# A change to a kernel

A Trainium2 kernel in raw Bass. Each change is traced through the code before it is run; then its result is given, and at the end why.

## The inputs

The reference program's inputs, by name, type and shape:

~~~text
L0_attn_u: float32 [4, 1024, 256]
L0_attn_in_proj_w: float32 [1288, 256]
L0_attn_conv_w: float32 [768, 1, 4]
L0_attn_conv_b: float32 [768]
L0_attn_dt_bias: float32 [8]
L0_attn_A_log: float32 [3, 8]
L0_attn_D: float32 [8]
L0_attn_norm_w: float32 [512]
L0_attn_out_proj_w: float32 [256, 512]
L0_ffn_gate_w: float32 [8, 256]
L0_ffn_gate_b: float32 [8]
L0_ffn_w1: float32 [8, 256, 352]
L0_ffn_b1: float32 [8, 352]
L0_ffn_w3: float32 [8, 256, 352]
L0_ffn_b3: float32 [8, 352]
L0_ffn_w2: float32 [8, 352, 256]
L0_ffn_b2: float32 [8, 256]
L0_ffn_sw1: float32 [256, 352]
L0_ffn_sb1: float32 [352]
L0_ffn_sw3: float32 [256, 352]
L0_ffn_sb3: float32 [352]
L0_ffn_sw2: float32 [352, 256]
L0_ffn_sb2: float32 [256]
~~~

## The kernel

This version passes the check below. Parts that the changes do not touch are left out, as marked.

~~~python
from contextlib import ExitStack
import concourse.bass as bass
from concourse import mybir
F32 = mybir.dt.float32
F32R = mybir.dt.float32r
I32 = mybir.dt.int32
ALU = mybir.AluOpType
ACT = mybir.ActivationFunctionType
AX = mybir.AxisListType
P = 128
PASSES = ((0, 0), (0, 1), (1, 0))
EPS = 1e-5
# ... lines 13 to 18 left out
def mixer(nc, uT, u, w_in, conv_w, conv_b, rows, norm_w, w_out, x1_dram, xg):
    D, TOK = uT.shape
    KT = D // P
    T = 512
    CH = T // P
    SEQ = 1024
    NBLK = TOK // T
    NSEQ = TOK // SEQ
    H, HD = 8, 64
    DI = H * HD
    CT = (DI + 2 * P) // P
# ... lines 30 to 34 left out
    assert SEQ == 2 * T and CH * H == 32
    with ExitStack() as ctx:
        def sb(name, shape, dt=F32):
            return ctx.enter_context(nc.sbuf_tensor(name, shape, dt))
        def bank(name, cols=512):
            return ctx.enter_context(nc.psum_tensor(name, [P, cols], F32))
        def sem(name):
            return ctx.enter_context(nc.semaphore(name))
        win = sb("win", [P, KT, COLS])
        win_hi = sb("win_hi", [P, KT, DTC], F32R)
        win_lo = sb("win_lo", [P, KT, DTC], F32R)
# ... lines 46 to 48 left out
        cw = sb("cw", [P, CT, TAPS])
        cb = sb("cb", [P, CT])
# ... lines 51 to 56 left out
        after = sb("after", [P, P])
        ones = sb("ones", [P, P])
        ident = sb("ident", [P, P])
# ... lines 60 to 62 left out
        ut = [sb(f"ut{i}", [P, KT, T]) for i in range(2)]
        u_hi = [sb(f"u_hi{i}", [P, KT, T], F32R) for i in range(2)]
        u_lo = [sb(f"u_lo{i}", [P, KT, T], F32R) for i in range(2)]
        pre = [sb(f"pre{i}", [P, CT, TAPS - 1 + T]) for i in range(2)]
        xbc = [sb(f"xbc{i}", [P, CT, T]) for i in range(2)]
# ... lines 68 to 97 left out
        own = sb("own", [P, (NBLK + 1) * CH, 2])
# ... lines 99 to 105 left out
        s_w = sem("s_w")
        ut_in = [sem(f"ut_in{i}") for i in range(2)]
# ... lines 108 to 117 left out
        uhi_done = sem("uhi_done")
# ... lines 119 to 160 left out
        uT_v = uT.rearrange("(k p) (b t) -> b p k t", p=P, t=T)
        u_v = u.rearrange("(b c p) d -> b p c d", p=P, c=CH)
        x1_v = x1_dram.rearrange("b (c p) d -> b p c d", p=P)
        own_rows = xg[0:TOK + T]
        xg_v = own_rows.rearrange("(b c p) d -> b p c d", p=P, c=CH)
        NW = 6
        ITEMS = [[["dt", 0], [1, 2]], [[3], [4]], [[5], ["cs"]], [["z0", "z1"], ["z2", "z3"]]]
        ORDER = [x for slot in ITEMS for half in slot for x in half]
        NI = len(ORDER)
        def after_chunk(j):
            return j + HEAD
        def after_block(n):
            return n + HEAD
        SP_OPS = 14
        def softplus(m, i=SP_OPS):
            return m * SP_OPS + i + 1
        def taps(m, tile, i=TAPS - 1):
            return (m * CT + tile) * (TAPS - 1) + i
# ... lines 179 to 189 stand in the diff
            empty = xg[TOK + T:].rearrange("(t h p) d -> h p t d", p=P, h=2)
            for h in range(2):
                sp.dma_start(empty[h], spare[:, h, :].unsqueeze(1).broadcast_to([P, empty.shape[2], D + 2])).then_inc(xg_set, 16)
            def step(s, par, last):
                n = s * 2 + par
                sp.wait_ge(x1_ready, after_block(n - 2))
                sp.dma_start(ur[par][:], u_v[n]).then_inc(ur_in[par], 16)
                if not last:
                    sp.wait_ge(ip_ps, (n + 1) * NI)
                    sp.dma_start(ut[par][:], uT_v[n + 2]).then_inc(ut_in[par], 16)
# ... lines 200 to 202 left out
            with sp.Fori(0, NSEQ - 1) as s:
# ... lines 204 to 207 left out
            sp.wait_ge(x1_ready, after_block(NBLK - 1))
            sp.dma_start(x1_v[NBLK], x1[1][:]).then_inc(x1_out, 16)
            sp.dma_start(xg_v[NBLK][:, :, 0:D], x1[1][:]).then_inc(x1_out, 16)
            sp.wait_ge(x1_out, 32 * (NBLK + 2))
            sp.wait_ge(xg_set, 48)
        @block.gpsimd
        def _(pool):
            for s_, start in ((steps_ready, 2), (xw_ready, 2), (xd_ready, 2), (y_ready, 2), (g_ready, 2),
                              (ulo_done, 2), (rms_ready, 1), (rs_ready, 1)):
                pool.sem_inc(s_, start)
            pool.sem_inc(x1_out, 32)
            pool.sem_inc(ur_in[1], 16)
            for t, value in ((upto, 1.0), (after, 1.0), (ident, 0.0), (ones, 1.0), (c_eps, EPS), (c_inv, 1.0 / DI),
# ... lines 221 to 224 left out
            pool.wait_ge(s_const, NSET)
            nc.gpsimd.affine_select(out=upto[:], in_=upto[:], compare_op=ALU.is_ge, fill=0.0, base=0,
                                    pattern=[[1, P]], channel_multiplier=-1).then_inc(s_const, 1)
            nc.gpsimd.affine_select(out=after[:], in_=after[:], compare_op=ALU.is_ge, fill=0.0, base=-1,
                                    pattern=[[-1, P]], channel_multiplier=1).then_inc(s_const, 1)
            nc.gpsimd.affine_select(out=ident[:], in_=ident[:], compare_op=ALU.not_equal, fill=1.0, base=0,
                                    pattern=[[-1, P]], channel_multiplier=1).then_inc(s_const, 1)
            nc.gpsimd.memset(spare[:], 0.0).then_inc(s_spare, 1)
            nc.gpsimd.memset(own[:, :, 1], 1.0).then_inc(s_spare, 1)
            nc.gpsimd.iota(own[:, :, 0:1].bitcast(I32), [[P, (NBLK + 1) * CH], [1, 1]], 0, 1).then_inc(s_spare, 1)
# ... lines 235 to 241 stand in the diff
                                        ALU.subtract).then_inc(ulo_done, 1)
            def make_steps(c, n, par, k):
                if k == 0:
                    pool.wait_ge(sp_chain, softplus(n))
                pool.wait_ge(seg_ps, after_chunk(c - 1))
                nc.gpsimd.tensor_tensor(
                    steps[:], upto[:].unsqueeze(1).broadcast_to([P, H, P]),
                    la[par][:, k * H:(k + 1) * H].unsqueeze(2).broadcast_to([P, H, P]), ALU.mult).then_inc(steps_ready, 1)
            def heads(t):
                return t[:].rearrange("p (h d) -> p h d", h=H)
# ... lines 252 to 294 left out
            with pool.Fori(0, NSEQ - 1) as s:
# ... lines 296 to 299 left out
            n = NBLK
            pool.wait_ge(ss_ready, after_chunk(n * CH - 1))
            nc.gpsimd.tensor_tensor(rms[:], ss[1][:], c_inv[:], ALU.mult).then_inc(rms_chain, 1)
            pool.wait_ge(rms_chain, n * 2 + 1)
            nc.gpsimd.tensor_tensor(rms[:], rms[:], c_eps[:], ALU.add).then_inc(rms_chain, 1)
            pool.wait_ge(rms_chain, n * 2 + 2)
            nc.gpsimd.tensor_tensor(rms[:], rms[:], c_mhalf[:], ALU.pow).then_inc(rms_ready, 1)
            norm_scale(n)
        @block.scalar
        def _(act):
# ... lines 310 to 324 stand in the diff
                act.wait_ge(ip_ps, m * NI + j + 1)
                if item == "dt":
                    act.wait_ge(sp_chain, softplus(m - 1))
                    nc.scalar.copy(v_raw[:], b[:, 0:CH * H]).then_inc(ip_ev, 1)
                elif item == "cs":
                    nc.scalar.activation(dec[par][:], b[:, 0:3 * CH * H].rearrange("p (a c) -> p a c", a=3),
                                         ACT.Exp).then_inc(ip_ev, 1)
                elif isinstance(item, str):
                    nc.scalar.activation(zs[par][:, int(item[1]), :], b[:], ACT.Silu).then_inc(ip_ev, 1)
                else:
                    if item == 0:
                        if not (isinstance(m, int) and m == 0):
                            act.wait_ge(yo_ps, after_chunk(m * CH - CH - 1))
                    nc.scalar.copy(pre[par][:, item, TAPS - 1:], b[:])
                    nc.scalar.activation(xbc[par][:, item, :], b[:], ACT.Identity, bias=cb[:, item:item + 1],
                                         scale=cw[:, item, TAPS - 1:TAPS]).then_inc(ip_ev, 1)
# ... lines 341 to 346 left out
            def silu(m, par):
                act.wait_ge(taps_done, taps(m, CT - 1))
# ... lines 349 to 353 left out
            def g_high(c):
                act.wait_ge(gt_ps, after_chunk(c))
                act.wait_ge(out_ps, after_chunk(c - 1))
                nc.scalar.copy(g_hi[:].rearrange("p a b -> p (a b)"), yo_bank[:]).then_inc(ghi_done, 1)
            def take_out(c, par, k):
                act.wait_ge(out_ps, after_chunk(c))
                nc.scalar.copy(x1[par][:, k, :], out_bank).then_inc(out_ev, 1)
            def step(s, par, last):
                n = s * 2 + par
                more = not (last and par == 1)
                for k in range(CH):
# ... lines 365 to 369 left out
                    nc.scalar.copy(xs[:], xt_bank[:]).then_inc(xs_ready, 1)
# ... lines 371 to 376 left out
                    for half in range(2):
                        if more:
                            for item in ITEMS[k][half]:
                                evacuate(n + 1, 1 - par, item)
                    if more and k == 1:
                        softplus_ln(n + 1)
                    if k == 2 and not last:
                        split_hi(n + 2, par, s + 1)
                    if k == 1:
                        act.wait_ge(x1_out, 32 * (n + 1))
# ... lines 387 to 399 stand in the diff
                step(s, 1, False)
            step(NSEQ - 1, 0, True)
            step(NSEQ - 1, 1, True)
            c = NBLK * CH
            square(c - 1, 1, CH - 1)
            g_high(c - 1)
            take_out(c - 1, 1, CH - 1)
        @block.vector
        def _(dve):
            for s_, start in ((cbm_ready, 2), (mt_ready, 2), (y1_done, 2), (t2_done, 2), (st_scaled, 2), (st_ready, 2),
                              (glo_done, 1), (dtw_ready, 2), (sp_chain, 1), (res_done, 1), (stat_done, 1), (mv_ready, 1), (x1_ready, 1)):
                dve.sem_inc(s_, start)
            dve.wait_ge(s_w, 16 * NW)
# ... lines 413 to 422 left out
            nc.vector.tensor_tensor(win_lo[:], win[:, :, 0:DTC], win_hi[:].bitcast(F32), ALU.subtract).then_inc(s_setup_v, 1)
            dve.wait_ge(s_setup_a, 3)
            nc.vector.tensor_tensor(wo_lo[:], wo[:], wo_hi[:].bitcast(F32), ALU.subtract).then_inc(s_setup_v, 1)
# ... lines 426 to 431 left out
            def convolve(s, m, par, tile):
                dve.wait_ge(ip_ev, m * NI + ORDER.index(tile) + 1)
                if par == 1:
                    nc.vector.tensor_copy(pre[1][:, tile, 0:TAPS - 1], pre[0][:, tile, T:T + TAPS - 1]).then_inc(halo_done, 1)
                    dve.wait_ge(halo_done, s * CT + tile + 1)
                for tap in range(TAPS - 1):
                    if tap:
                        dve.wait_ge(taps_done, taps(m, tile, tap))
                    nc.vector.scalar_tensor_tensor(out=xbc[par][:, tile, :], in0=pre[par][:, tile, tap:tap + T],
                                                   scalar=cw[:, tile, tap:tap + 1], in1=xbc[par][:, tile, :],
                                                   op0=ALU.mult, op1=ALU.add).then_inc(taps_done, 1)
            def softplus_a(m):
                dve.wait_ge(ip_ev, m * NI + ORDER.index("dt") + 1)
# ... lines 445 to 462 left out
            def softplus_c(m, par):
                dve.wait_ge(sp_ln, after_block(m))
                dve.wait_ge(sp_chain, softplus(m, 9))
                nc.vector.tensor_tensor(v_q[:], v_l[:], v_q[:], ALU.mult).then_inc(sp_chain, 1)
                dve.wait_ge(sp_chain, softplus(m, 10))
                nc.vector.tensor_tensor(v_q[:], v_q[:], v_p[:], ALU.add).then_inc(sp_chain, 1)
                dve.wait_ge(sp_chain, softplus(m, 11))
                nc.vector.scalar_tensor_tensor(out=dt[par][:], in0=v_dt[:], scalar=0.0, in1=v_q[:], op0=ALU.max,
                                               op1=ALU.add).then_inc(sp_chain, 1)
                dve.wait_ge(sp_chain, softplus(m, 12))
                nc.vector.tensor_tensor(by_chunk(la[par]), by_chunk(dt[par]), by_head(negA[:]), ALU.mult).then_inc(sp_chain, 1)
                dve.wait_ge(sp_chain, softplus(m, 13))
                nc.vector.tensor_scalar(la[par][:], la[par][:], LOG_ZERO, None, ALU.max).then_inc(sp_chain, 1)
            def end_weights(m, par):
                dve.wait_ge(ip_ev, m * NI + ORDER.index("cs") + 1)
                nc.vector.tensor_tensor(dtw[par][:], dt[par][:], dec[par][:, 1, :], ALU.mult).then_inc(dtw_ready, 1)
            def g_low(c):
                dve.wait_ge(ghi_done, after_chunk(c))
                nc.vector.tensor_tensor(g_lo[:].rearrange("p a b -> p (a b)"), yo_bank[:],
                                        g_hi[:].rearrange("p a b -> p (a b)").bitcast(F32), ALU.subtract).then_inc(glo_done, 1)
# ... lines 483 to 500 left out
            def normalise(n, par):
                q = 1 - par
                dve.wait_ge(rs_ready, after_block(n - 1))
                for k in range(CH):
                    ins = nc.vector.tensor_scalar(x1[q][:, k, :], x1[q][:, k, :], mv[:, k, 0:1], rs[:, k:k + 1],
                                                  ALU.subtract, ALU.mult)
# ... lines 507 to 511 left out
            def step(s, par, last):
# ... lines 513 to 515 left out
                for k in range(CH):
# ... lines 517 to 541 left out
                    if more:
# ... lines 543 to 546 left out
                        for half in range(2):
                            for item in ITEMS[k][half]:
                                if isinstance(item, int):
                                    convolve(s + par, m, 1 - par, item)
                        if k == 1:
                            softplus_c(m, 1 - par)
                        if k == 2:
                            end_weights(m, 1 - par)
                    if k == 1:
                        residual(s, n, par)
                    if k == 3:
# ... lines 558 to 566 stand in the diff
                step(s, 1, False)
            step(NSEQ - 1, 0, True)
            step(NSEQ - 1, 1, True)
            g_low(NBLK * CH - 1)
            residual(NSEQ, NBLK, 0)
            normalise(NBLK, 0)
        @block.tensor
        def _(pe):
            for s_, start in ((cb_ps, 2), (xt_ps, 2), (seg_ps, 2), (yo_ps, 2), (ds_ps, 2), (yd_ps, 2), (gt_ps, 1), (out_ps, 1)):
                pe.sem_inc(s_, start)
            pe.wait_ge(s_w, 16 * NW)
            pe.wait_ge(s_const, 17)
            pe.wait_ge(s_setup_v, 6)
            PASSES = ((0, 0), (0, 1), (1, 0))
            w_parts = (win_hi, win_lo)
            def project(m, par, item):
                j = ORDER.index(item)
                b = ip_bank[j % 2]
                u_parts = (u_hi[par], u_lo[par])
                if j == 0:
                    pe.wait_ge(ulo_done, after_block(m))
                if not (isinstance(m, int) and m == 0 and j < 2):
                    pe.wait_ge(ip_ev, m * NI + j - 1)
                if item == "dt":
                    for q in range(CH):
                        for k in range(KT):
                            ins = pe.matmul(b[:, q * H:(q + 1) * H], ut[par][:, k, q * P:(q + 1) * P],
                                            win[:, k, DTC:DTC + H], start=(k == 0), stop=(k == KT - 1))
                elif item == "cs":
# ... lines 596 to 598 left out
                else:
                    for k in range(KT):
                        for a, w in PASSES:
                            if isinstance(item, str):
                                q = int(item[1])
                                lhs, rhs = u_parts[a][:, k, q * P:(q + 1) * P], w_parts[w][:, k, 0:DI]
                            else:
                                lhs = w_parts[w][:, k, DI + item * P:DI + (item + 1) * P]
                                rhs = u_parts[a][:, k, :]
                            ins = pe.matmul(b[:], lhs, rhs, start=(k == 0 and a + w == 0), stop=(k == KT - 1 and a == 1))
                ins.then_inc(ip_ps, 1)
            def g_transposes(c):
                pe.wait_ge(g_ready, after_chunk(c))
                for q in range(OT):
                    ins = pe.transpose(yo_bank[:, q * P:(q + 1) * P], gb[:, q * P:(q + 1) * P], ident[:])
                ins.then_inc(gt_ps, 1)
            def out_project(c):
                for k in range(OT):
                    for a, w in PASSES:
# ... lines 618 to 620 left out
            def step(s, par, last):
                n = s * 2 + par
                more = not (last and par == 1)
                for k in range(CH):
# ... lines 625 to 630 left out
                    pe.transpose(cb_bank[:, P:2 * P], xbc[par][:, TB, tok], ident[:]).then_inc(cb_ps, 1)
                    pe.wait_ge(st_ready, after_chunk(c - 1))
                    for q in range(OT):
                        ins = pe.transpose(xt_bank[:, q * P:(q + 1) * P], xbc[par][:, q, tok], ident[:])
# ... lines 635 to 641 left out
                    if more:
                        for item in ITEMS[k][0]:
                            project(n + 1, 1 - par, item)
# ... lines 645 to 654 left out
                    if more:
                        for item in ITEMS[k][1]:
                            project(n + 1, 1 - par, item)
                    out_project(c - 1)
            for item in ORDER:
                project(0, 0, item)
            with pe.Fori(0, NSEQ - 1) as s:
# ... lines 662 to 665 left out
            c = NBLK * CH
# ... lines 667 to 669 left out
def route(nc, x1_dram, gate, rows, picks, wts, w1, w3, w2):
    slot_a, slot_b, w_a, w_b, eid, eid_f = picks
    D, E = gate.shape
    KT = D // P
# ... lines 674 to 676 left out
    TOK = (x1_dram.shape[0] - 1) * 512
    T = 512
    CH = T // P
    NBLK = TOK // T
    NC = TOK // P
    NS = TOK // TILE
    NR = routed_tiles(TOK, E)
# ... lines 684 to 688 left out
    with ExitStack() as ctx:
        def sb(name, shape, dt=F32):
            return ctx.enter_context(nc.sbuf_tensor(name, shape, dt))
        def sem(name):
            return ctx.enter_context(nc.semaphore(name))
        xk = [sb(f"xk{i}", [P, CH, D]) for i in range(XR)]
        gate_f = sb("gate_f", [P, KT, E])
        gate_hi = sb("gate_hi", [P, KT, E], F32R)
        gate_lo = sb("gate_lo", [P, KT, E], F32R)
        gate_b = sb("gate_b", [P, 48])
        ident = sb("r_ident", [P, P])
        lower = sb("r_lower", [P, P])
        ones = sb("r_ones", [P, P])
        before = sb("before", [P, E, E])
        fills = sb("fills", [P, MAXT])
        tile_ids = sb("tile_ids", [P, NR])
        mx, sm, rc, mn, sb_f, wt = (sb("r_" + n, [P, NC]) for n in ("mx", "sm", "rc", "mn", "sb", "wt"))
        sh, es, sc, bi, rank, sel, cum0, cum1, slot, m, in_a, in_b, prod = (
            sb("r_" + n, [P, NC, E]) for n in ("sh", "es", "sc", "bi", "rank", "sel", "cum0", "cum1", "slot", "m", "in_a", "in_b", "prod"))
        parts = sb("r_parts", [P, 8, KT * T // 2], F32R)
        x_hi, x_lo = ([parts[:, i + j:i + j + 2, :].rearrange("p a (k t) -> p (a k t)", k=1).rearrange("p (k t) -> p k t", k=KT)
# ... lines 710 to 727 stand in the diff
        order = [NE - 1] + list(range(NE - 1))
        def rows2(t, e):
            return t[:, e * HT:(e + 1) * HT, :]
        block = ctx.enter_context(nc.Block())
        @block.sync
        def _(sp):
            for dst, src in ((gate_f, gate.rearrange("(k p) e -> p k e", p=P)), (gate_b, rows.partition_broadcast(P))):
                sp.dma_start(dst[:], src).then_inc(s_w, 16)
            def load(b):
                sp.dma_start(xk[b % XR][:], x_v[b + 1]).then_inc(x_in[b % XR], 16)
            for b in range(NBLK):
# ... lines 739 to 747 left out
        def _(pool):
            for t, value in ((ident[:], 0.0), (lower[:], 1.0), (ones[:], 1.0), (before[:], 1.0), (eid[:, 0:NS], E), (eid_f[:, 0:NS], float(E))):
# ... lines 750 to 753 left out
            nc.gpsimd.affine_select(out=ident[:], in_=ident[:], compare_op=ALU.not_equal, fill=1.0, base=0,
# ... lines 755 to 757 left out
            nc.gpsimd.affine_select(out=before[:], in_=before[:], compare_op=ALU.is_ge, fill=0.0, base=-1,
                                    pattern=[[1, E], [-1, E]], channel_multiplier=0).then_inc(s_const, 1)
            for n, e in enumerate(order[:-SPLIT_V]):
                for i in range(2):
                    pool.wait_ge(w_high, 3 * n + i + 1)
                    nc.gpsimd.tensor_tensor(w13_lo[:, i, :, e, :], w13_lo[:, i, :, e, :].bitcast(F32),
                                            w13_hi[:, i, :, e, :].bitcast(F32), ALU.subtract).then_inc(w_low, 1)
                pool.wait_ge(w_high, 3 * n + 3)
                nc.gpsimd.tensor_tensor(rows2(w2_lo, e), rows2(w2_lo, e).bitcast(F32),
                                        rows2(w2_hi, e).bitcast(F32), ALU.subtract).then_inc(w_low, 1)
        @block.scalar
        def _(act):
            act.wait_ge(s_w, 32)
            nc.scalar.copy(gate_hi[:], gate_f[:]).then_inc(s_set_a, 1)
            act.sem_inc(hi_done, 2)
            def high(b, par):
                act.wait_ge(xt_ps, b + 1)
                act.wait_ge(rt_ps, b + 1)
# ... lines 776 to 784 stand in the diff
                act.wait_ge(w_in[e], 48)
                for i in range(2):
                    nc.scalar.copy(w13_hi[:, i, :, e, :], w13_lo[:, i, :, e, :].bitcast(F32)).then_inc(w_high, 1)
                nc.scalar.copy(rows2(w2_hi, e), rows2(w2_lo, e).bitcast(F32)).then_inc(w_high, 1)
        @block.vector
        def _(dve):
            dve.wait_ge(s_set_a, 1)
            nc.vector.tensor_tensor(gate_lo[:], gate_f[:], gate_hi[:].bitcast(F32), ALU.subtract).then_inc(s_set_v, 1)
            dve.sem_inc(lo_done, 2)
            def low(b, par):
                dve.wait_ge(hi_done, b + 3)
# ... lines 796 to 811 stand in the diff
            nc.vector.reciprocal(rc[:], sm[:]).then_inc(chain, 1)
            dve.wait_ge(chain, 4)
            nc.vector.tensor_tensor(sc[:], es[:], over_e(rc), ALU.mult).then_inc(chain, 1)
            dve.wait_ge(chain, 5)
            nc.vector.tensor_tensor(bi[:], sc[:], gate_b[:, 40:48].unsqueeze(1).broadcast_to([P, NC, E]), ALU.add).then_inc(chain, 1)
            dve.wait_ge(chain, 6)
            mine = bi[:].unsqueeze(3).broadcast_to([P, NC, E, E])
            other = bi[:].unsqueeze(2).broadcast_to([P, NC, E, E])
            nc.vector.tensor_tensor(above, other, mine, ALU.is_gt).then_inc(chain, 1)
            nc.vector.tensor_tensor(equal, other, mine, ALU.is_equal).then_inc(chain, 1)
            dve.wait_ge(chain, 8)
            nc.vector.tensor_tensor(equal, equal.bitcast(F32), before[:].unsqueeze(1).broadcast_to([P, NC, E, E]), ALU.mult).then_inc(chain, 1)
# ... lines 824 to 826 left out
            nc.vector.tensor_reduce(rank[:], above.bitcast(F32), AX.X, ALU.add).then_inc(chain, 1)
# ... lines 828 to 834 left out
            for i in range(5):
                a, b = cums[i % 2], cums[1 - i % 2]
                nc.vector.tensor_copy(b[:, 0:step], a[:, 0:step])
                nc.vector.tensor_tensor(b[:, step:], a[:, step:], a[:, 0:NC - step], ALU.add).then_inc(chain, 1)
# ... lines 839 to 841 left out
            assert step == NC
            nc.vector.tensor_tensor(full[:], cum[:, NC - 1].unsqueeze(2).broadcast_to([P, E, MAXT]),
                                    fills[:].unsqueeze(1).broadcast_to([P, E, MAXT]), ALU.is_gt).then_inc(chain, 1)
            nc.vector.tensor_tensor(free[:], cum[:], total, ALU.subtract).then_inc(chain, 1)
            dve.wait_ge(chain, 20)
            nc.vector.tensor_reduce(ntiles[:], full[:], AX.X, ALU.add).then_inc(chain, 1)
            nc.vector.tensor_tensor(prod[:], free[:], pos, ALU.add).then_inc(chain, 1)
            dve.wait_ge(chain, 22)
            nc.vector.tensor_tensor(base_p[:], ntiles[:].unsqueeze(1).broadcast_to([P, E, E]), before[:], ALU.mult).then_inc(chain, 1)
            dve.wait_ge(chain, 23)
            nc.vector.tensor_reduce(base[:], base_p[:], AX.X, ALU.add).then_inc(chain, 1)
            dve.wait_ge(chain, 24)
            nc.vector.scalar_tensor_tensor(out=slot[:], in0=base[:].unsqueeze(1).broadcast_to([P, NC, E]), scalar=float(TILE),
# ... lines 855 to 857 left out
            nc.vector.tensor_tensor(past[:], tile_ids[:].unsqueeze(2).broadcast_to([P, NR, E]),
                                    ends[:].unsqueeze(1).broadcast_to([P, NR, E]), ALU.is_ge).then_inc(chain, 1)
            nc.vector.scalar_tensor_tensor(out=m[:], in0=slot[:], scalar=BIG, in1=sel[:], op0=ALU.subtract, op1=ALU.mult).then_inc(chain, 1)
            dve.wait_ge(chain, 28)
            nc.vector.tensor_reduce(last[:], past[:], AX.X, ALU.add).then_inc(chain, 1)
            nc.vector.tensor_reduce(mn[:], m[:], AX.X, ALU.min).then_inc(chain, 1)
            dve.wait_ge(chain, 30)
            nc.vector.tensor_scalar(eid[:, NS:NS + NR], last[:], float(E - 1), None, ALU.min)
            nc.vector.tensor_scalar(eid_f[:, NS:NS + NR], last[:], float(E - 1), None, ALU.min).then_inc(chain, 1)
            nc.vector.tensor_scalar(slot_a[:], mn[:], BIG + TOK + T, None, ALU.add).then_inc(chain, 1)
            nc.vector.tensor_tensor(in_a[:], m[:], over_e(mn), ALU.is_equal).then_inc(chain, 1)
            dve.wait_ge(chain, 33)
            nc.vector.tensor_tensor(in_b[:], sel[:], in_a[:], ALU.subtract).then_inc(chain, 1)
            nc.vector.tensor_tensor(prod[:], sc[:], in_a[:], ALU.mult).then_inc(chain, 1)
            dve.wait_ge(chain, 35)
            nc.vector.tensor_reduce(w_a[:], prod[:], AX.X, ALU.add).then_inc(chain, 1)
# ... lines 874 to 876 left out
            nc.vector.tensor_reduce(sb_f[:], slot[:], AX.X, ALU.add).then_inc(chain, 1)
            dve.wait_ge(chain, 39)
            nc.vector.tensor_reduce(w_b[:], prod[:], AX.X, ALU.add).then_inc(chain, 1)
            nc.vector.tensor_scalar(slot_b[:], sb_f[:], float(TOK + T), None, ALU.add).then_inc(chain, 1)
            for n in range(NE - SPLIT_V, NE):
                e = order[n]
                for i in range(2):
                    dve.wait_ge(w_high, 3 * n + i + 1)
                    nc.vector.tensor_tensor(w13_lo[:, i, :, e, :], w13_lo[:, i, :, e, :].bitcast(F32),
                                            w13_hi[:, i, :, e, :].bitcast(F32), ALU.subtract).then_inc(w_low, 1)
                dve.wait_ge(w_high, 3 * n + 3)
                nc.vector.tensor_tensor(rows2(w2_lo, e), rows2(w2_lo, e).bitcast(F32),
# ... lines 889 to 894 stand in the diff
            x_parts, gate_parts = (x_hi, x_lo), (gate_hi, gate_lo)
            def transposes(s, j):
                b = s * XR + j
                pe.wait_ge(x_in[j % XR], (s + j // XR + 1) * 16)
                pe.wait_ge(lo_done, b + 1)
                for k in range(KT):
                    for c in range(CH):
                        ins = pe.transpose(xt_bank[j % 2][k][:, c * P:(c + 1) * P], xk[j % XR][:, c, k * P:(k + 1) * P], ident[:])
# ... lines 903 to 915 stand in the diff
                    transposes(s, j + 1)
                    logits(s * XR + j, j % 2)
            s = NBLK // XR - 1
            for j in range(XR):
                if j + 1 < XR:
                    transposes(s, j + 1)
                logits(s * XR + j, j % 2)
            pe.wait_ge(chain, 12)
            flat = sel[:].rearrange("p c e -> p (c e)")
            for i, mask in enumerate((lower, ones)):
                ins = pe.matmul(cnt_bank[:, i].rearrange("p c e -> p (c e)"), mask[:], flat, start=True, stop=True)
            ins.then_inc(cnt_ps, 1)
def experts(nc, wts, picks, xg, acc, biases):
    w13_hi, w13_lo, w2_hi, w2_lo = wts
    slot_a, slot_b, w_a, w_b, eid, eid_f = picks
    KT = w13_hi.shape[2]
# ... lines 932 to 934 left out
    D = w2_hi.shape[2]
    TOK = acc.shape[0] - 512
# ... lines 937 to 945 left out
    with ExitStack() as ctx:
        def sb(name, shape, dt=F32):
            return ctx.enter_context(nc.sbuf_tensor(name, shape, dt))
        def bank(name, cols=512):
            return ctx.enter_context(nc.psum_tensor(name, [P, cols], F32))
        def sem(name):
            return ctx.enter_context(nc.semaphore(name))
        ident = sb("ident2", [P, P])
        xin = [sb(f"xin{i}", [P, HV, D + 2]) for i in range(2)]
        x_hi = [sb(f"x_hi{i}", [P, KT, TILE], F32R) for i in range(2)]
        x_lo = [sb(f"x_lo{i}", [P, KT, TILE], F32R) for i in range(2)]
# ... lines 957 to 992 left out
        def pipeline(eng, prepare, hidden, close, turn):
# ... lines 994 to 997 left out
            with eng.Fori(0, NT // U) as s:
# ... lines 999 to 1013 left out
        block = ctx.enter_context(nc.Block())
        @block.sync
        def _(sp):
# ... lines 1017 to 1026 left out
            with sp.Fori(0, NSTEP - 1) as s:
# ... lines 1028 to 1034 left out
            with sp.Fori(NSTEP, NT // U) as s:
# ... lines 1036 to 1039 left out
        def _(pool):
            pool.sem_inc(gone, HEAD)
            for t, value in ((ident[:], 0.0), (is_hi[:], 1.0), (is_lo[:], 1.0), (bias_f, 0.0), (g[0][:], 0.0), (g[1][:], 0.0)):
# ... lines 1043 to 1045 left out
            nc.gpsimd.affine_select(out=ident[:], in_=ident[:], compare_op=ALU.not_equal, fill=1.0, base=0,
# ... lines 1047 to 1051 left out
            def row_load(s):
                pool.dma_start(xrow[:], xg[bass.ds(s * SG * P + 512, SG * P), :].rearrange("(c p) d -> p c d", p=P)).then_inc(row_in, 16)
            def settle(t):
                pool.wait_ge(added, 16 * HV * (t + 1))
                pool.sem_inc(gone, 1)
            def add(t, j):
# ... lines 1058 to 1060 left out
                pool.sem_inc(passed, 1)
                for h in range(HV):
                    nc.gpsimd.indirect_dma_start(acc, bass.IndirectOffsetOnAxis(dest[j][:, h:h + 1], 0), y_sb[j % 2][:, h, :], None,
                                                 compute_op=ALU.add).then_inc(added, 16)
            def scatter(idx):
                for c in range(SG):
                    nc.gpsimd.indirect_dma_start(xg, bass.IndirectOffsetOnAxis(idx[:, c:c + 1], 0), xrow[:, c, :], None).then_inc(scattered, 16)
            def put(dst, src, s):
                return nc.gpsimd.tensor_copy(dst, src[:, bass.ds(s * SG, SG)])
            pool.wait_ge(s_split, 3)
            def scatter_step(s, first=False, last=False):
                pool.wait_ge(row_in, (s + 1) * 16)
                pool.sem_inc(passed, 1)
# ... lines 1074 to 1077 left out
                pool.sem_inc(passed, 1)
# ... lines 1079 to 1082 left out
                pool.sem_inc(passed, 1)
                put(xrow[:, :, D + 1], w_b, s).then_inc(set_done, 3)
                pool.wait_ge(set_done, 6 * s + 6)
                pool.sem_inc(passed, 1)
# ... lines 1087 to 1097 left out
            with pool.Fori(1, NSTEP - 1) as s:
                scatter_step(s)
            scatter_step(NSTEP - 1, last=True)
            with pool.Fori(NSTEP, NT // U) as s:
# ... lines 1102 to 1107 left out
        def _(act):
            for s_, start in ((xhi_done, HEAD), (h1_out, HEAD * HV), (silu_done, HEAD * HV), (hi_done, HEAD), (y_ready, HEAD)):
                act.sem_inc(s_, start)
            act.wait_ge(s_bias, 32)
            nc.scalar.copy(bias[:], bias_f).then_inc(s_split, 1)
            def x_high(s, j):
# ... lines 1114 to 1116 left out
                nc.scalar.copy(x_hi[j % 2][:], xt_bank[:].rearrange("p (k t) -> p k t", k=KT)).then_inc(xhi_done, 1)
            def silu(s, j):
                t = s * U + j
                for h in range(HV):
                    act.wait_ge(h1_ps, part(t, h))
                    act.wait_ge(ht_ps, after(t - 2))
                    nc.scalar.copy(g[j % 2][:, h, 0:HD], h_bank[h][0][:, 0:HD]).then_inc(h1_out, 1)
# ... lines 1124 to 1133 left out
            def high(s, j):
                t = s * U + j
                act.wait_ge(ht_ps, after(t))
                act.wait_ge(y_ps, after(t - 1))
                nc.scalar.copy(h_hi[:], ht_bank[:, 0:HT * TILE].rearrange("p (i t) -> p i t", i=HT)).then_inc(hi_done, 1)
            pipeline(act, x_high, silu, weigh, high)
        @block.vector
        def _(dve):
            for s_, start in ((xlo_done, HEAD), (g_done, HEAD * HV), (lo_done, HEAD)):
                dve.sem_inc(s_, start)
            dve.wait_ge(s_const, NCONST)
            dve.wait_ge(s_split, 1)
            nc.vector.tensor_tensor(bias_f, bias_f, bias[:].bitcast(F32), ALU.subtract).then_inc(s_split, 1)
# ... lines 1147 to 1152 left out
            def x_low(s, j):
                t = s * U + j
                dve.wait_ge(xhi_done, after(t))
                nc.vector.tensor_tensor(x_lo[j % 2][:], xt_bank[:].rearrange("p (k t) -> p k t", k=KT),
                                        x_hi[j % 2][:].bitcast(F32), ALU.subtract)
# ... lines 1158 to 1160 left out
                nc.vector.tensor_scalar(pick[j % U][:], eid_f[:, bass.ds(t, 1)].broadcast_to([P, P]), row_no[:, 0:1], None,
# ... lines 1162 to 1168 left out
            def low(s, j):
                t = s * U + j
                dve.wait_ge(hi_done, after(t))
                nc.vector.tensor_tensor(h_lo[:], ht_bank[:, 0:HT * TILE].rearrange("p (i t) -> p i t", i=HT),
                                        h_hi[:].bitcast(F32), ALU.subtract).then_inc(lo_done, 1)
            pipeline(dve, x_low, gated, lambda s, j: None, low)
        @block.tensor
        def _(pe):
            for s_, start in ((xt_ps, HEAD), (h1_ps, HEAD * HV), (h_ps, HEAD * HV), (y_ps, HEAD), (ht_ps, HEAD)):
                pe.sem_inc(s_, start)
            pe.wait_ge(s_const, NCONST)
            pe.wait_ge(s_split, 3)
            x_parts, h_parts = (x_hi, x_lo), (h_hi, h_lo)
            w13_parts, w2_parts = (w13_hi, w13_lo), (w2_hi, w2_lo)
            def expert_of(t):
                return pe.value_load(eid[0:1, bass.ds(t, 1)], min_val=0, max_val=NE - 1)
            def transposes(s, j):
# ... lines 1186 to 1188 left out
                for k in range(KT):
                    for h in range(HV):
                        ins = pe.transpose(xt_bank[:, k * TILE + h * P:k * TILE + (h + 1) * P], xin[j % 2][:, h, k * P:(k + 1) * P], ident[:])
                ins.then_inc(xt_ps, 1)
            def hidden(s, j):
# ... lines 1194 to 1196 left out
                for h in range(HV):
                    pe.wait_ge(g_done, part(t - 1, h))
                    pe.wait_ge(s_const, NCONST)
                    for n in range(2):
                        pe.matmul(h_bank[h][n][:, 0:HD], pick[j % U][:], bias[:, n * HD:(n + 1) * HD], start=True, stop=False)
                        for k in range(KT):
                            for a, w in PASSES:
                                ins = pe.matmul(h_bank[h][n][:, 0:HD], x_parts[a][j % 2][:, k, h * P:(h + 1) * P],
                                                w13_parts[w][:, n, k, bass.ds(e, 1), :].rearrange("p o c -> p (o c)"),
                                                start=False, stop=(k == KT - 1 and a == 1))
# ... lines 1207 to 1209 left out
            def turn(s, j):
                t = s * U + j
                pe.wait_ge(lo_done, after(t - 1))
                for h in range(HV):
                    pe.wait_ge(silu_done, part(t, h))
                    for i in range(HT):
                        ins = pe.transpose(ht_bank[:, i * TILE + h * P:i * TILE + (h + 1) * P], g[j % 2][:, h, i * P:(i + 1) * P], ident[:])
                ins.then_inc(ht_ps, 1)
            def down(s, j):
# ... lines 1219 to 1223 left out
                for h in range(HV):
                    pe.matmul(y_bank[:, h * D:(h + 1) * D], pick[j % U][:], bias[:, 2 * HD:2 * HD + D], start=True, stop=False)
                    for i in range(HT):
                        for a, w in PASSES:
                            ins = pe.matmul(y_bank[:, h * D:(h + 1) * D], h_parts[a][:, i, h * P:(h + 1) * P],
                                            w2_parts[w][:, bass.ds(e * HT + i, 1), :].rearrange("p o d -> p (o d)"),
# ... lines 1230 to 1232 left out
def finish(nc, acc, out):
    D = out.shape[1]
    T = 512
    CH = T // P
    NBLK = out.shape[0] // T
    with ExitStack() as ctx:
        def sb(name, shape):
            return ctx.enter_context(nc.sbuf_tensor(name, shape, F32))
        def sem(name):
            return ctx.enter_context(nc.semaphore(name))
        r = [sb(f"r{i}", [P, CH, D]) for i in range(NBLK)]
        stat = [sb(f"f_stat{i}", [P, CH, 6]) for i in range(NBLK)]
        mv = [sb(f"f_mv{i}", [P, CH, 2]) for i in range(NBLK)]
        rs = [sb(f"f_rs{i}", [P, CH]) for i in range(NBLK)]
        nb = [sb(f"f_nb{i}", [P, CH]) for i in range(NBLK)]
# ... lines 1248 to 1250 left out
        loaded = [sem(f"f_in{i}") for i in range(NBLK)]
# ... lines 1252 to 1255 left out
        block = ctx.enter_context(nc.Block())
        @block.sync
        def _(sp):
            for b in range(NBLK):
                sp.dma_start(r[b][:], acc_v[b]).then_inc(loaded[b], 16)
            for b in range(NBLK):
# ... lines 1262 to 1264 left out
            sp.wait_ge(stored, NBLK * 16)
        @block.gpsimd
        def _(pool):
# ... lines 1268 to 1271 left out
            for b in range(NBLK):
# ... lines 1273 to 1279 left out
                nc.gpsimd.tensor_tensor(nb[b][:], c_zero[:], nb[b][:], ALU.subtract).then_inc(rs_chain, 1)
        @block.vector
        def _(dve):
# ... lines 1283 to 1291 left out
            def scale(b):
                dve.wait_ge(rs_chain, 4 * b + 4)
                for k in range(CH // 2):
                    ins = nc.vector.tensor_scalar(r[b][:, k, :], r[b][:, k, :], mv[b][:, k, 0:1], rs[b][:, k:k + 1], ALU.subtract, ALU.mult)
                ins.then_inc(done_v, 1)
            for b in range(NBLK):
# ... lines 1298 to 1300 left out
            scale(NBLK - 1)
        @block.scalar
        def _(act):
            for b in range(NBLK):
# ... lines 1305 to 1308 left out
def build(nc, a, out):
# ... lines 1310 to 1318 left out
    with ExitStack() as ctx:
        picks = [ctx.enter_context(nc.sbuf_tensor(n, [P, k], dt)) for n, k, dt in (
            ("slot_a", tok // P, I32), ("slot_b", tok // P, I32), ("w_a", tok // P, F32), ("w_b", tok // P, F32), ("eid", nt, I32), ("eid_f", nt, F32))]
        wts = [ctx.enter_context(nc.sbuf_tensor(n, s, F32R)) for n, s in (
# ... lines 1323 to 1327 left out
def _layout(inputs):
# ... lines 1329 to 1331 left out
    D = u.shape[1]
    H = g["f_sw1"].shape[1]
    HP = (H + P - 1) // P * P
    a = {
        "uT": u.T, "u": u, "w_in": g["in_proj_w"].T,
        "conv_w": g["conv_w"][:, 0, :].reshape(-1, P, 4).transpose(1, 0, 2), "conv_b": g["conv_b"].reshape(-1, P).T,
        "rows": np.concatenate([g["A_log"].ravel(), g["dt_bias"], g["D"], g["f_gate_b"]]),
        "norm_w": g["norm_w"].reshape(-1, P).T, "w_out": g["out_proj_w"].T,
# ... lines 1340 to 1348 left out
    a["f_gate"] = g["f_gate_w"].T
# ... lines 1350 to 1362 left out
~~~

## The check

Each version is built for the chip and then run in the instruction-level simulator with its race detector on. The run must end, and the outputs must be finite and agree with the reference within bounds. A version can fail by a data race, a semaphore race, a deadlock, NaN or inf, wrong values, a read of memory that it has not written, or a refusal by the build. The simulator fills memory that was never written with NaN and refuses most reads of bytes that still belong to an earlier tile.

## Change 1, to the kernel above

~~~diff
--- before.py
+++ after.py
@@ -179,11 +179,11 @@
         block = ctx.enter_context(nc.Block())
         @block.sync
         def _(sp):
+            sp.dma_start(ut[0][:], uT_v[0]).then_inc(ut_in[0], 16)
             for dst, src in ((win, w_in.rearrange("(k p) c -> p k c", p=P)), (wo, w_out.rearrange("(k p) c -> p k c", p=P)),
                              (cw, conv_w), (nw, norm_w), (cb, conv_b)):
                 sp.dma_start(dst[:], src).then_inc(s_w, 16)
             sp.dma_start(rowb[:], rows.partition_broadcast(P)).then_inc(s_w, 16)
-            sp.dma_start(ut[0][:], uT_v[0]).then_inc(ut_in[0], 16)
             sp.dma_start(ut[1][:], uT_v[1]).then_inc(ut_in[1], 16)
             sp.wait_ge(s_spare, 4)
             sp.dma_start(own_rows.rearrange("(c p) d -> p c d", p=P)[:, :, D:D + 2], own[:]).then_inc(xg_set, 16)
@@ -235,7 +235,6 @@
             pool.wait_ge(s_spare, 3)
             nc.gpsimd.iota(spare[:, :, D:D + 1].bitcast(I32), [[P, 2], [1, 1]], 0, 1).then_inc(s_spare, 1)
             pool.wait_ge(s_const, NSET + 3)
-            pool.wait_ge(s_w, 16 * NW)
             def split_lo(n, par):
                 pool.wait_ge(uhi_done, after_block(n))
                 nc.gpsimd.tensor_tensor(u_lo[par][:], ut[par][:], u_hi[par][:].bitcast(F32),
@@ -310,15 +309,17 @@
             for s_, start in ((ss_ready, 1), (ghi_done, 1), (out_ev, 1), (xs_ready, 2), (exp_done, 2),
                               (uhi_done, 2), (silu_done, 2), (dec_ready, 2), (sp_exp, 2), (sp_ln, 2)):
                 act.sem_inc(s_, start)
+            def split_hi(n, par, i):
+                act.wait_ge(ut_in[par], 16 * (i + 1))
+                nc.scalar.copy(u_hi[par][:], ut[par][:]).then_inc(uhi_done, 1)
+            split_hi(0, 0, 0)
             act.wait_ge(s_w, 16 * NW)
             nc.scalar.activation(expA[:], rowb[:, 0:24].rearrange("p (a h) -> p a h", a=3), ACT.Exp).then_inc(s_setup_a, 1)
             nc.scalar.copy(win_hi[:], win[:, :, 0:DTC]).then_inc(s_setup_a, 1)
             act.wait_ge(s_setup_v, 1)
             nc.scalar.copy(wo_hi[:], wo[:]).then_inc(s_setup_a, 1)
             act.wait_ge(s_const, 17)
-            def split_hi(n, par, i):
-                act.wait_ge(ut_in[par], 16 * (i + 1))
-                nc.scalar.copy(u_hi[par][:], ut[par][:]).then_inc(uhi_done, 1)
+            split_hi(1, 1, 0)
             def evacuate(m, par, item):
                 j = ORDER.index(item)
                 b = ip_bank[j % 2]
@@ -387,13 +388,12 @@
                     take_out(c - 1, *before)
                 if more:
                     silu(n + 1, 1 - par)
-            split_hi(0, 0, 0)
-            split_hi(1, 1, 0)
-            for item in ORDER[:NI]:
-                if item == "cs":
+            for item in ORDER:
+                evacuate(0, 0, item)
+                if item == "dt":
                     softplus_exp(0)
+                if item == 1:
                     softplus_ln(0)
-                evacuate(0, 0, item)
             silu(0, 0)
             with act.Fori(0, NSEQ - 1) as s:
                 step(s, 0, False)
@@ -558,9 +558,11 @@
                         normalise(n, par)
             softplus_a(0)
             softplus_b(0)
-            for tile in range(CT):
+            convolve(0, 0, 0, 0)
+            convolve(0, 0, 0, 1)
+            softplus_c(0, 0)
+            for tile in range(2, CT):
                 convolve(0, 0, 0, tile)
-            softplus_c(0, 0)
             end_weights(0, 0)
             with dve.Fori(0, NSEQ - 1) as s:
                 step(s, 0, False)
@@ -710,18 +712,22 @@
                        for j in (0, 2)] for i in (0, 4))
         above, equal = (parts[:, i:i + 4, :].rearrange("p a (c e f) -> p (a c) e f", e=E, f=E) for i in (0, 4))
         full = sb("full", [P, E, MAXT])
+        lt = sb("lt", [E, T])
+        lg = m
         ntiles, base, ends = (sb("r_" + n, [P, E]) for n in ("ntiles", "base", "ends"))
         base_p = sb("base_p", [P, E, E])
         last = sb("last", [P, NR])
         past = sb("past", [P, NR, E])
         xt_bank = [[ctx.enter_context(nc.psum_tensor(f"r_xt{i}{k}", [P, T], F32)) for k in range(KT)] for i in range(2)]
-        lg_bank = ctx.enter_context(nc.psum_tensor("lg_bank", [P, NC, E], F32))
+        lt_bank = ctx.enter_context(nc.psum_tensor("lt_bank", [E, T], F32))
+        lg_bank = ctx.enter_context(nc.psum_tensor("lg_bank", [P, 2, CH, E], F32))
         cnt_bank = ctx.enter_context(nc.psum_tensor("cnt_bank", [P, 2, NC, E], F32))
         s_w, s_const, s_set_a, s_set_v = sem("r_w"), sem("r_const"), sem("r_set_a"), sem("r_set_v")
         x_in = [sem(f"r_x_in{i}") for i in range(XR)]
         xt_ps, hi_done, lo_done, rt_ps = sem("r_xt_ps"), sem("r_hi"), sem("r_lo"), sem("r_ps")
         w_in = [sem(f"w_in{i}") for i in range(NE)]
         w_high, w_low = sem("w_high"), sem("w_low")
+        lt_out, lg_ps, lg_set = sem("lt_out"), sem("lg_ps"), sem("lg_set")
         chain, exp_done, cnt_ps = sem("r_chain"), sem("r_exp"), sem("cnt_ps")
         NCONST = 11
         x_v = x1_dram.rearrange("b (c p) d -> b p c d", p=P)
@@ -776,9 +782,20 @@
                 for k in range(KT):
                     ins = nc.scalar.copy(x_hi[par][:, k, :], xt_bank[par][k][:])
                 ins.then_inc(hi_done, 1)
-            with act.Fori(0, NBLK // 2) as s:
-                high(s * 2, 0)
+            def take_logits(b):
+                act.wait_ge(rt_ps, b + 3)
+                act.wait_ge(lg_ps, b + 1)
+                nc.scalar.copy(lt[:], lt_bank[:]).then_inc(lt_out, 1)
+            act.sem_inc(lt_out, 1)
+            high(0, 0)
+            with act.Fori(0, NBLK // 2 - 1) as s:
                 high(s * 2 + 1, 1)
+                take_logits(s * 2)
+                high(s * 2 + 2, 0)
+                take_logits(s * 2 + 1)
+            high(NBLK - 1, 1)
+            take_logits(NBLK - 2)
+            take_logits(NBLK - 1)
             act.wait_ge(chain, 2)
             nc.scalar.activation(es[:], sh[:], ACT.Exp).then_inc(exp_done, 1)
             for e in order:
@@ -796,16 +813,26 @@
                 for k in range(KT):
                     ins = nc.vector.tensor_tensor(x_lo[par][:, k, :], xt_bank[par][k][:], x_hi[par][:, k, :].bitcast(F32), ALU.subtract)
                 ins.then_inc(lo_done, 1)
-            with dve.Fori(0, NBLK // 2) as s:
-                low(s * 2, 0)
+            def take(b, par):
+                dve.wait_ge(lg_ps, b + 2)
+                nc.vector.tensor_copy(lg[:, bass.ds(b * CH, CH), :], lg_bank[:, par]).then_inc(lg_set, 1)
+            dve.sem_inc(lg_set, 2)
+            low(0, 0)
+            with dve.Fori(0, NBLK // 2 - 1) as s:
                 low(s * 2 + 1, 1)
+                take(s * 2, 0)
+                low(s * 2 + 2, 0)
+                take(s * 2 + 1, 1)
+            low(NBLK - 1, 1)
+            take(NBLK - 2, 0)
+            take(NBLK - 1, 1)
             def over_e(t):
                 return t[:].unsqueeze(2).broadcast_to([P, NC, E])
-            dve.wait_ge(rt_ps, NBLK + 2)
+            dve.wait_ge(lg_set, NBLK + 2)
             dve.wait_ge(s_const, NCONST)
-            nc.vector.tensor_reduce(mx[:], lg_bank[:], AX.X, ALU.max).then_inc(chain, 1)
+            nc.vector.tensor_reduce(mx[:], lg[:], AX.X, ALU.max).then_inc(chain, 1)
             dve.wait_ge(chain, 1)
-            nc.vector.tensor_tensor(sh[:], lg_bank[:], over_e(mx), ALU.subtract).then_inc(chain, 1)
+            nc.vector.tensor_tensor(sh[:], lg[:], over_e(mx), ALU.subtract).then_inc(chain, 1)
             dve.wait_ge(exp_done, 1)
             nc.vector.tensor_reduce(sm[:], es[:], AX.X, ALU.add).then_inc(chain, 1)
             dve.wait_ge(chain, 3)
@@ -889,6 +916,7 @@
                                         rows2(w2_hi, e).bitcast(F32), ALU.subtract).then_inc(w_low, 1)
         @block.tensor
         def _(pe):
+            pe.sem_inc(lg_ps, 1)
             pe.sem_inc(rt_ps, 2)
             pe.wait_ge(s_const, NCONST)
             pe.wait_ge(s_set_v, 1)
@@ -903,13 +931,17 @@
                 ins.then_inc(xt_ps, 1)
             def logits(b, par):
                 pe.wait_ge(lo_done, b + 3)
+                pe.wait_ge(lt_out, b + 1)
+                for k in range(KT):
+                    for a, w in PASSES:
+                        ins = pe.matmul(lt_bank[:], gate_parts[w][:, k, :], x_parts[a][par][:, k, :],
+                                        start=(k == 0 and a + w == 0), stop=(k == KT - 1 and a == 1))
+                ins.then_inc(rt_ps, 1)
+                pe.wait_ge(lt_out, b + 2)
+                pe.wait_ge(lg_set, b + 1)
                 for c in range(CH):
-                    for k in range(KT):
-                        for a, w in PASSES:
-                            ins = pe.matmul(lg_bank[:, bass.ds(b * CH + c, 1), :].rearrange("p o e -> p (o e)"),
-                                            x_parts[a][par][:, k, c * P:(c + 1) * P], gate_parts[w][:, k, :],
-                                            start=(k == 0 and a + w == 0), stop=(k == KT - 1 and a == 1))
-                ins.then_inc(rt_ps, 1)
+                    ins = pe.transpose(lg_bank[:, par, c, :], lt[:, c * P:(c + 1) * P], ident[0:E, 0:E])
+                ins.then_inc(lg_ps, 1)
             transposes(0, 0)
             with pe.Fori(0, NBLK // XR - 1) as s:
                 for j in range(XR):
~~~

### Trace

1. Hunks in order.
 - Sync: the `ut[0]` load moves ahead of the weight loads (`ut_in[0]`).
 - Pool: `pool.wait_ge(s_w, 16 * NW)` is removed before `split_lo`.
 - Scalar: `split_hi(0, 0, 0)` moves ahead of the `s_w` wait, and `split_hi(1, 1, 0)` after `s_const`. In the prologue `softplus_exp` now follows "dt" and `softplus_ln` follows item 1.
 - Vector: `softplus_c(0, 0)` moves between tiles 1 and 2.
 - Route: new SBUF `lt` [E, T], alias `lg = m`, new PSUM `lt_bank` [E, T], `lg_bank` reshaped to [P, 2, CH, E], and semaphores `lt_out`, `lg_ps`, `lg_set`.
 - Route loops: scalar gains `take_logits`, vector gains `take`, and tensor computes transposed logits and then transposes them back.

2. Sync and Pool. Each load keeps its own semaphore, and `s_w` still totals 16 * 6. `split_lo` waits `uhi_done`, which follows `split_hi`, which follows `ut_in`; it reads only `ut` and `u_hi`. Does anything later on Pool need the weights? `make_steps` waits `sp_chain, softplus(n)`, from vector, which passed its own `s_w` wait. Lines 252 to 294 are left out; the printed lines show no bare use.

3. Scalar prologue. `uhi_done` starts at 2, and the two `split_hi` calls take it to 3 and 4 as before. `act.wait_ge(s_const, 17)` is fed by Pool's set-up, which is issued before `split_lo`, so no cycle forms there.

4. Softplus order. `ORDER` is dt, 0, 1, 2, 3, 4, 5, cs, z0 to z3; NI = 12.
 Scalar: evacuate dt (`ip_ev` 1), `softplus_exp`, evacuate 0 (2), evacuate 1 (3), `softplus_ln`, and the rest.
 Vector: `softplus_a` on `ip_ev` 1, `softplus_b`, tile 0 on `ip_ev` 2, tile 1 on 3, then `softplus_c` on `sp_ln`.
 Can each side wait for the other? Tile 1 needs only the evacuation that precedes `softplus_ln`. The bodies of `softplus_exp`, `softplus_ln` and `softplus_b` are left out, but their chain inputs come from `softplus_a` and `softplus_b`, both issued before the convolutions. Tensor runs on to item 1 since up to there `project` waits only `ulo_done` (at dt) and `ip_ev` j - 1. `taps_done` keeps its tile order. No cycle in the printed lines.

5. Route sizes. The five doublings with `assert step == NC` give NC = 32, hence TOK = 4096 and NBLK = 8. `lt_bank` is 512 fp32, exactly one bank. `lg_bank` is 2 * 4 * 8 = 64 fp32, 256 bytes in all, so both `par` halves lie together in one bank. `xt_bank` is 2 * KT banks; KT's value is in left-out text. `lt` adds 2 KiB per partition; the total cannot be formed.

6. Operands. The matmul puts `gate_parts[w][:, k, :]` as stationary with 8 columns and 512 moving columns, giving [8, 512] in one bank. The first pass has start at k = 0, a + w = 0. The transpose of `lt[:, c*P:(c+1)*P]` ([8, 128]) with `ident[0:E, 0:E]` gives [128, 8]. `ident` is covered by tensor's `s_const` wait. The math and the block order agree with the old logits.

7. Counts, first trips. Starts: `rt_ps` 2, `lo_done` 2, `lt_out` 1, `lg_ps` 1, `lg_set` 2.
 - b = 0: tensor needs `lo_done` 3 and `lt_out` 1; matmuls take `rt_ps` to 3. Scalar does `high(1)` (tensor has already issued its transposes), then `take_logits(0)` on `rt_ps` 3 and `lg_ps` 1, making `lt_out` 2. Tensor passes `lt_out` 2 and `lg_set` 1, transposes, `lg_ps` 2.
 - b = 1: `lo_done` 4, `lt_out` 2, `rt_ps` 4; scalar's `high(2)` needs `rt_ps` 3; `take_logits(1)` on `lg_ps` 2; tensor transposes after `lt_out` 3 and `lg_set` 2, the initial value.
 - Middle, b = 4: transposes need `lt_out` 6 and `lg_set` 5; the latter is after `take(2)`.
 - Last: `high(7)`, `take_logits(6)`, `take_logits(7)`; `take(7)` brings `lg_set` to 10 = NBLK + 2, which vector waits for. Loops of 3 trips cover blocks 0 to 5. No deadlock.

8. Reuse of `lt_bank` and `lt`. Matmul b waits `lt_out` b + 1, meaning the copy of b - 1 is complete. The copy of b waits `lg_ps` b + 1, meaning the transposes of b - 1 have read `lt`. `x_hi` reuse: `high(b)` waits `rt_ps` b + 1, after the matmuls of b - 2. All hold.

9. `lg = m`, and `above`/`equal` on `parts`. Vector enters after `lg_set` 10, behind `lg_ps` 9, behind the final `lt_out`, behind the final `rt_ps`; so `parts` is free. `m` is rewritten only after `sh` has read `lg`, under later `chain` waits. Every one of the 32 chunks of `lg` is filled by a `take`.

10. `lg_bank` between tensor and vector. The same bytes are guarded: transposes of b write half b % 2 after `lg_set` b + 1, hence after `take(b - 2)`. But what of the other half, read by `take(b - 1)`? Take b = 1: vector runs `low(1)`, then `take(0)`, which waits `lg_ps` 2 and reads `lg_bank[:, 0]`. Tensor's logits(1) needs `lo_done` 4 (from `low(1)`), `lt_out` 3 and `lg_set` 2. `lg_set` is 2 before any take. So transposes into `lg_bank[:, 1]` may be issued while `take(0)` has yet to run.

11. Does another path order that pair? `lt_out` 3 comes from `take_logits(1)`, after `high(2)`; `high(2)` waits `xt_ps` 3 and `rt_ps` 3. `xt_ps` 3 comes from transposes of block 2, which wait `lo_done` 3. None of these includes `take(0)`; the lo_done that follows it is `low(2)`'s, which tensor meets only at logits(2). In the other direction `take(0)` waits only for block 0's transposes. For a middle pair, b = 4, `take(3)` likewise follows `low(4)` and has no edge to the transposes of 4. The pair is unordered on every trip.

12. Consequence. The Trainium skill's PSUM page states that a TensorE write and a VectorE read on the same bank and quadrant collide even at disjoint columns, and that the hardware does not arbitrate. Both accesses cover all 128 partitions of one 256-byte tensor. In usual timing `take` would finish while the six matmuls and the scalar copy run, but that is speed, not an order; a detector that goes by ordering reports it.

13. Weighing. The prologue moves, new counters, aliases and operands close. The remaining fault is the double-buffered `lg_bank` held inside one bank, with tensor writing one half while vector may read the other. It would be met in route's first loop trip. The doubt is whether the detector judges banks by order or by actual overlap. The forecast is a data race of the PSUM bank kind.

Verdict before the run: it fails with a data race (chance of passing: 33 in 100).

### Result

The version failed with a data race.

~~~text
PsumBankConflict: PSUM bank conflict (core 0): PE WRITE(lg_bank) and the earlier DVE READ(lg_bank) both use PSUM bank 5, partitions 0-31, and nothing orders them: the earlier instruction is DVE instruction #713 and engine PE is only synchronized with DVE instructions through #712.
Prior Instruction I-3454 : DVE TensorCopy out=[dt.float32@r_m_set:R[DVE_tmp_3461][[256, 128], [1, 32]]] in=[dt.float32@lg_bank_set:[[64, 128], [1, 32]]]  update:S[lg_set]++1
Current Instruction I-3651 :  PE Matmult wait:S[lg_set]>=2 out=[dt.float32@lg_bank_set+32:[[64, 128], [1, 8]]] in=[dt.float32@r_ident_set:[[128, 8], [1, 8]], dt.float32@lt_set:[[512, 8], [1, 128]]] start_tensor_calc=True stop_tensor_calc=True is_transpose=True tile_size=(32, 128) tile_position=(0, 0) 
~~~

## Trying a fix

Steps 10 and 11 found it: I-3651 is a transpose of block 1 into `lg_bank` half 1, waiting `lg_set` >= 2; I-3454, DVE #713, is `take(0)` reading half 0 of bank 5. Tensor must wait for `take(b - 1)`, count `b + 2`; this needs no extra bank.

~~~diff
--- before.py
+++ after.py
@@ -939,5 +939,5 @@
                 ins.then_inc(rt_ps, 1)
                 pe.wait_ge(lt_out, b + 2)
-                pe.wait_ge(lg_set, b + 1)
+                pe.wait_ge(lg_set, b + 2)
                 for c in range(CH):
                     ins = pe.transpose(lg_bank[:, par, c, :], lt[:, c * P:(c + 1) * P], ident[0:E, 0:E])
~~~

`lg_set` starts at 2, so block 0 passes at once and block b waits until `take(b - 1)` has finished reading. That take needs only `low(b)` and `lg_ps` at b + 1, both already reachable, so no cycle forms; the next increment, from `take(b)`, follows this wait through `lg_ps`. `lt_bank` and `xt_bank` are already ordered by bank. The remaining risk is a later fault in left-out lines or wrong values. Chance of passing: 88 in 100.

The patched version passed the check.

The pass confirms, for this check, that waiting for `take(b - 1)` orders the pair on every trip and that no second fault was hidden; the patched version was not run on a chip. The patch cures the fault. It rules out only the overlap of block b's transposes with `take(b - 1)`, which the bank rule forbids, and keeps the rest of the change. The prologue hunks passed only together with the route hunks, so none is proven alone.

## Why change 1 failed

The deciding rule is from the Trainium skill's PSUM page: TensorE and VectorE must not access one bank and quadrant at the same time, disjoint columns included. The checker enforces it by order. On a chip an overlap raises `PSUM_COLLISION` and mostly corrupts the read, by that page; whether timing makes them overlap is not run. Before the change vector read `lg_bank` only after all blocks, behind `rt_ps` at NBLK + 2.

The trace in hindsight. Steps 10 and 11 decided it, and their counts recompute: `lg_set` 2 at block 1, `take(b - 2)` behind b + 1, `lo_done` 3 and 4, `xt_ps` 3, `rt_ps` 3. The run settles the doubt of step 13: the checker goes by order, not by actual overlap. Step 5 left KT to left-out text, but printed lines fix it: `above` takes 4 * KT * T // 2 elements of `parts` per partition and is used as [P, NC, E, E], so 1024 * KT = 32 * 8 * 8 and KT = 2. Step 12's "six matmuls" is therefore right. Steps 2 and 4 rested partly on left-out Pool and softplus lines; the pass of the patched version, with those parts unchanged, settles them for this check.

To carry over. When a PSUM buffer is split into alternating halves, check whether the halves share a bank and a 32-partition quadrant. If they do, a TensorE write to one half and another engine's read of the other half must be ordered, one way or the other. Here the write comes second, so recount its wait, with the semaphore's initial value, for the previous block, not the one before it.
